# A change to a kernel

A Trainium2 kernel in raw Bass. Each change is traced through the code before it is run; then its result is given, and at the end why.

## The inputs

From the reference program:

~~~python
kernel_name = 'mk_gnn_preln_d2_gnn_r32_10fe89'
~~~

The reference program's inputs, by name, type and shape:

~~~text
x: float32 [50000, 128]
src: int32 [50000]
dst: int32 [50000]
edge_attr_64: float32 [50000, 64]
L0_gnn_Wq: float32 [128, 128]
L0_gnn_bq: float32 [128]
L0_gnn_Wk: float32 [128, 128]
L0_gnn_bk: float32 [128]
L0_gnn_Wv: float32 [128, 128]
L0_gnn_bv: float32 [128]
L0_gnn_Wskip: float32 [128, 128]
L0_gnn_bskip: float32 [128]
L1_gnn_W_kernel: float32 [128, 256]
L1_gnn_W_bias: float32 [256]
L1_gnn_We_kernel: float32 [64, 128]
L1_gnn_We_bias: float32 [128]
~~~

## The kernel

This version passes the check below. Parts that the changes do not touch are left out, as marked.

~~~python
from contextlib import ExitStack
import numpy as np
import concourse.bass as bass
from concourse import mybir
from concourse.alu_op_type import AluOpType as ALU
F32 = mybir.dt.float32
BF16 = mybir.dt.bfloat16
I32 = mybir.dt.int32
ACT = mybir.ActivationFunctionType
AX_X = mybir.AxisListType.X
N, D, E, HEADS, DE = 50000, 128, 50000, 4, 64
CH = D // HEADS
NODES = 100
TILES = N // NODES
WIN = 128
B = 10
BATCHES = TILES // B
PAIRS = B // 2
BH = B * HEADS
EPS = 1e-5
BIG = 3.0e38
SCALE = 1.0 / float(np.sqrt(CH))
ROWS = 125
EROWS = E // ROWS
TG = TILES // ROWS
RSQRT_BITS = float(0x5F3759DF)
NEWTON = 3
N_IDX, N_SEG, N_STAT, N_TILE, N_MID, N_FIN = 4, 3, 5 + 3 * NEWTON, 3 * PAIRS, 4, 4 * PAIRS
N_OUT = 3 * PAIRS
class Batch:
    def __init__(self, off, i=None):
        self.off, self.i = off, i
    def plus(self, n):
        return Batch(self.off + n, self.i)
    @property
    def par(self):
        return self.off % 2
    @property
    def known(self):
        return self.i is None
    def count(self, per, n):
        return self.off * per + n if self.known else self.i * (2 * per) + (self.off * per + n)
    def half(self, per, n):
        return (self.off // 2) * per + n if self.known else self.i * per + ((self.off // 2) * per + n)
def wait(eng, sem, value):
    if isinstance(value, int) and value <= 0:
        return
    eng.wait_ge(sem, value)
def pairs_ahead(k, j):
    return k.plus(j // PAIRS), j % PAIRS
def exists(k):
    return not k.known or 0 <= k.off < BATCHES
def steps(eng, body, first, last):
    inner = first + 3
    rounds = (last - 2 - inner) // 2
    for n in range(first, inner):
        body(Batch(n))
    with eng.Fori(0, rounds) as i:
        for n in (inner, inner + 1):
            body(Batch(n, i))
    for n in range(inner + 2 * rounds, last + 1):
        body(Batch(n))
def build(nc, x, edges, ea, Wq, bq, Wk, bk, Wv, bv, Ws, bs, W1, b1, We, be, out):
    x1 = nc.dram_tensor("x1_rows", (N, D), F32, kind="Internal").ap()
    starts_dram = nc.dram_tensor("window_starts", (TG, ROWS), I32, kind="Internal").ap()
    with ExitStack() as ctx:
        def sb(name, shape, dt=F32):
            return ctx.enter_context(nc.sbuf_tensor("sb_" + name, shape, dt))
        def bank(name):
            return ctx.enter_context(nc.psum_tensor("ps_" + name, [128, 512], F32))
        def sem(name):
            return ctx.enter_context(nc.semaphore(name))
# ... lines 73 to 112 left out
        xn = sb("xn", [NODES, 2, B, D])
        xs = sb("xs", [128, 2, B, D])
        st = sb("st", [128, 2, 2 * B, 6])
        ssum = sb("ssum", [128, 2 * B])
        sdif = sb("sdif", [128, 2 * B])
        svar = sb("svar", [128, 2 * B])
        sd2 = sb("sd2", [128, 2 * B])
        sv2 = sb("sv2", [128, 2 * B])
        var = sb("var", [128, 2 * B])
        guess = sb("guess", [128, 2, 2 * B], I32)
        nwt = sb("nwt", [128, 2, 2 * B])
        rstd = sb("rstd", [128, 2, 2 * B])
        shift = sb("shift", [128, 2, 2 * B])
# ... lines 126 to 128 left out
        qkv = sb("qkv", [128, 2, B, 3 * D])
# ... lines 130 to 135 left out
        xsk = sb("xsk", [NODES, 2, B, D])
        den = sb("den", [NODES, 2, HEADS])
        rden = sb("rden", [NODES, 2, HEADS])
        att = sb("att", [NODES, 2, D])
        xo = sb("xo", [NODES, 2, B, D])
        eaw = sb("eaw", [128, 2, B, 128])
        aggT = sb("aggT", [128, 2, 3, NODES])
        yself = sb("yself", [NODES, 2, D])
        deg = sb("deg", [NODES, 2, 1])
# ... lines 145 to 160 left out
        class Layer:
            def __init__(self, n):
                def s(name):
                    return sem(f"L{n}_{name}")
                self.win = [s("win_loaded0"), s("win_loaded1")]
                self.xn = [s("nodes_loaded0"), s("nodes_loaded1")]
                self.ea = [s("edge_feat_loaded0"), s("edge_feat_loaded1")]
                self.gat = [s("gathered0"), s("gathered1")]
                self.stored = [s("stored0"), s("stored1")]
                self.idx = s("idx_step")
                self.turned_idx = s("idx_turned")
                self.cols = s("gather_cols_ready")
                self.member = s("member_built")
                self.stat = s("stat_step")
                self.seg = s("segment_step")
                self.spread = s("rows_spread")
                self.shift = s("shift_ready")
                self.relu = s("relu_done")
                self.hT = s("h_turned")
                self.hT_sb = s("h_turned_copied")
                self.mT = s("member_turned")
                self.mT_sb = s("member_turned_copied")
                self.qkv = s("qkv_ready")
                self.qkv_sb = s("qkv_copied")
                self.dv = s("skip_and_qe_ready")
                self.tile = s("tile_step")
                self.aT = s("alpha_turned")
                self.maxT = s("max_turned")
                self.mid = s("mid_step")
                self.exp = s("exp_done")
                self.agg = s("agg_ready")
                self.fin = s("fin_step")
        L0, L1 = Layer(0), Layer(1)
# ... lines 194 to 196 left out
        def _(sp):
# ... lines 198 to 218 left out
            def windows(k):
                p = k.par
                wait(sp, L0.idx, k.plus(-2).count(N_IDX, 2))
                sp.wait_ge(starts_in, 16)
                for t in range(B):
                    start = sp.value_load(starts[0:1, bass.ds(k.count(B, t), 1)], min_val=0, max_val=E - WIN)
                    sp.dma_start(rows_i[t:t + 1, p, :],
                                 edges[bass.ds(start, WIN), :].rearrange("(o e) two -> o (e two)", o=1)
                                 ).then_inc(L0.win[p], 16)
            def features(k):
                p = k.par
                wait(sp, L1.agg, k.plus(-2).count(B, B))
                sp.wait_ge(starts_in, 16)
                for t in range(B):
                    start = sp.value_load(starts[0:1, bass.ds(k.count(B, t), 1)], min_val=0, max_val=E - WIN)
                    sp.dma_start(eaw[:, p, t, 0:DE], ea[bass.ds(start, WIN), :]).then_inc(L1.ea[p], 16)
            def nodes(L, k, table):
                p = k.par
                wait(sp, L.tile, k.plus(-2).count(N_TILE, N_TILE))
                wait(sp, L.relu, k.plus(-2).count(2 * B, 2 * B))
                rows = table[bass.ds(k.count(B * NODES, 0), B * NODES), :]
                sp.dma_start(xn[:, p, :, :], rows.rearrange("(t n) d -> n t d", n=NODES)).then_inc(L.xn[p], 16)
            def store(L, k, table, done_sem, per):
                p = k.par
                sp.wait_ge(done_sem, k.count(per, per))
                rows = table[bass.ds(k.count(B * NODES, 0), B * NODES), :]
                sp.dma_start(rows.rearrange("(t n) d -> n t d", n=NODES), xo[:, p, :, :]).then_inc(L.stored[p], 16)
            def step(L, table, to, done, per, k):
                if exists(k.plus(1)):
                    nodes(L, k.plus(1), table)
                    if L is L1:
                        features(k.plus(1))
                if L is L0 and exists(k.plus(3)):
                    windows(k.plus(3))
                if exists(k.plus(-1)):
                    store(L, k.plus(-1), to, done, per)
# ... lines 255 to 259 left out
            for p in range(2):
                sp.wait_ge(L0.stored[p], 16 * (BATCHES // 2))
            nodes(L1, Batch(0), x1)
            features(Batch(0))
# ... lines 264 to 267 left out
        def _(pool):
            pool.memset(ones[:], 1.0).then_inc(const_made, 1)
            pool.memset(ident[:], 0.0).then_inc(const_made, 1)
            pool.memset(rep[:], 0.0).then_inc(const_made, 1)
            pool.iota(iota[:], pattern=[[1, NODES]], base=0, channel_multiplier=0,
                      allow_small_or_imprecise_dtypes=True).then_inc(const_made, 1)
            pool.iota(n0tab[:], pattern=[[B * NODES, BATCHES]], base=0, channel_multiplier=NODES,
                      allow_small_or_imprecise_dtypes=True).then_inc(const_made, 1)
            pool.iota(thr[:], pattern=[[ROWS * NODES, TG]], base=0, channel_multiplier=NODES,
                      allow_small_or_imprecise_dtypes=True).then_inc(const_made, 1)
            pool.wait_ge(const_made, 6)
            pool.affine_select(out=ident[:], in_=ident[:], compare_op=ALU.not_equal, fill=1.0, base=0,
                               pattern=[[-1, 128]], channel_multiplier=1).then_inc(const_made, 1)
            pool.affine_select(out=rep[:].rearrange("p (t h) -> p t h", h=HEADS),
                               in_=rep[:].rearrange("p (t h) -> p t h", h=HEADS),
                               compare_op=ALU.not_equal, fill=1.0, base=0,
                               pattern=[[-1, B], [0, HEADS]], channel_multiplier=1).then_inc(const_made, 1)
            pool.wait_ge(search, 4)
            for g in range(TG):
                pool.indirect_dma_start(out=row_e[:, g, :], out_offset=None, in_=dst_rows,
                                        in_offset=bass.IndirectOffsetOnAxis(ap=row_i[:, g:g + 1], axis=0)
                                        ).then_inc(rows_gather, 16)
            def gathers(L, k, table):
                p = k.par
                pool.wait_ge(L.cols, k.count(1, 1))
                for t in range(B):
                    if t % 2 == 0:
                        wait(pool, L.relu, k.plus(-2).count(2 * B, 2 * t + 4))
                        pool.wait_ge(const_made, 8)
                    pool.indirect_dma_start(out=xs[:, p, t, :], out_offset=None, in_=table,
                                            in_offset=bass.IndirectOffsetOnAxis(ap=src_idx[:, p, t:t + 1], axis=0)
                                            ).then_inc(L.gat[p], 16)
            steps(pool, lambda k: gathers(L0, k, x), 0, BATCHES - 1)
            for p in range(2):
                pool.wait_ge(L0.stored[p], 16 * (BATCHES // 2))
            steps(pool, lambda k: gathers(L1, k, x1), 0, BATCHES - 1)
        @block.vector
        def _(dve):
# ... lines 306 to 309 left out
            dve.memset(bmsg[:], 0.0).then_inc(zeroed, 1)
            dve.memset(st[:], 0.0).then_inc(zeroed, 1)
            dve.memset(hT[:], 0.0).then_inc(zeroed, 1)
            dve.memset(alpha[:], 0.0).then_inc(zeroed, 1)
# ... lines 314 to 321 left out
            for g in range(TG):
                ins = dve.tensor_scalar(cmp1[:, g, :], ps_misc[0:ROWS, 0:EROWS], thr[:, g:g + 1], None, ALU.is_lt)
            ins.then_inc(search, 1)
            dve.wait_ge(search, 2)
            dve.tensor_reduce(cnt1[:], cmp1[:], AX_X, ALU.add).then_inc(search, 1)
            dve.wait_ge(search, 3)
            dve.tensor_scalar(row_f[:], cnt1[:], -1.0, 0.0, ALU.add, ALU.max)
            dve.tensor_scalar(row_i[:], cnt1[:], -1.0, 0.0, ALU.add, ALU.max).then_inc(search, 1)
            dve.wait_ge(rows_gather, 16 * TG)
            for g in range(TG):
                ins = dve.tensor_scalar(cmp2[:, g, :], row_e[:, g, 1::2], thr[:, g:g + 1], None, ALU.is_lt)
            ins.then_inc(search, 1)
            dve.wait_ge(search, 5)
            dve.tensor_reduce(cnt2[:], cmp2[:], AX_X, ALU.add).then_inc(search, 1)
            dve.wait_ge(search, 6)
            dve.scalar_tensor_tensor(lo_f[:], row_f[:], float(ROWS), cnt2[:], ALU.mult, ALU.add).then_inc(search, 1)
            dve.wait_ge(search, 7)
            dve.tensor_scalar(st_f[:], lo_f[:], float(E - WIN), None, ALU.min).then_inc(search, 1)
            dve.wait_ge(starts_turned, 1)
            dve.tensor_copy(st_i[:], ps_misc[0:TG, 0:ROWS]).then_inc(search, 1)
# ... lines 342 to 344 left out
            dve.wait_ge(bias_step, 1)
            dve.tensor_tensor(bres[:, 0, :], flat, bpart[:, 0, :], ALU.subtract).then_inc(bias_step, 1)
            dve.wait_ge(bias_step, 2)
            dve.tensor_copy(bpart[:, 1, :], bres[:, 0, :]).then_inc(bias_step, 1)
            dve.wait_ge(bias_step, 3)
            dve.tensor_tensor(bres[:, 1, :], bres[:, 0, :], bpart[:, 1, :], ALU.subtract).then_inc(bias_step, 1)
            dve.wait_ge(bias_step, 4)
            dve.tensor_copy(bpart[:, 2, :], bres[:, 1, :]).then_inc(bias_step, 1)
            dve.tensor_tensor(bmsg[:, 0:D], brow[:, 5, :], berow[:], ALU.add).then_inc(bias_step, 1)
            dve.memset(bmsg[:, D:D + 1], 1.0).then_inc(bias_step, 1)
            dve.tensor_copy(w1m[:, 0:D], w1[:, D:2 * D]).then_inc(bias_step, 1)
            def idx_rows(k):
                p = k.par
                dve.wait_ge(L0.win[p], k.half(16 * B, 16 * B))
                wait(dve, L0.turned_idx, k.plus(-2).count(1, 1))
                wait(dve, L0.spread, k.plus(-2).count(1, 1))
                pairs = rows_i[:, p, :].rearrange("b (e two) -> b e two", two=2)
                dve.tensor_copy(rows_f[:, p, 0, :], pairs[:, :, 0]).then_inc(L0.idx, 1)
                dve.tensor_scalar(rows_f[:, p, 1, :], pairs[:, :, 1], n0tab[:, bass.ds(k.count(1, 0), 1)], None,
                                  ALU.subtract).then_inc(L0.idx, 1)
            def idx_cols(k):
                dve.wait_ge(L0.turned_idx, k.count(1, 1))
                cols = bass.ds(k.count(B, 0), B)
                dve.tensor_copy(src_all[:, cols], ps_misc[:, 0:B]).then_inc(L0.idx, 1)
                dve.tensor_copy(drel_all[:, cols], ps_misc[:, B:2 * B]).then_inc(L0.idx, 1)
            def gather_cols(L, k):
                dve.wait_ge(L0.idx, k.count(N_IDX, 3))
                wait(dve, L.gat[k.par], k.half(16 * B, 0))
                dve.tensor_copy(src_idx[:, k.par, :], src_all[:, bass.ds(k.count(B, 0), B)]).then_inc(L.cols, 1)
            def segment_mask(k):
                p = k.par
                dve.wait_ge(L0.spread, k.count(1, 1))
                wait(dve, L0.seg, k.plus(-1).count(N_SEG, N_SEG))
                dve.tensor_copy(drep[:], ps_misc[0:BH, 0:WIN]).then_inc(L0.seg, 1)
                dve.wait_ge(L0.seg, k.count(N_SEG, 1))
                dve.tensor_tensor(dne[:], drep[:, 1:WIN], drep[:, 0:WIN - 1], ALU.not_equal).then_inc(L0.seg, 1)
                dve.wait_ge(L0.seg, k.count(N_SEG, 2))
                dve.tensor_scalar(segm[:, p, 1:WIN], dne[:], -BIG, None, ALU.mult).then_inc(L0.seg, 1)
            def members(L, k, used_sem, used):
                p = k.par
                dve.wait_ge(L0.idx, k.count(N_IDX, 4))
                wait(dve, used_sem, used)
                dve.tensor_tensor(member[:, p, :, :], drel_all[:, bass.ds(k.count(B, 0), B)].unsqueeze(2).to_broadcast([128, B, NODES]),
                                  iota[:].unsqueeze(1).to_broadcast([128, B, NODES]), ALU.is_equal
                                  ).then_inc(L.member, 1)
            def stats(L, k):
                p = k.par
                dve.wait_ge(L.xn[p], k.half(16, 16))
                dve.wait_ge(L.gat[p], k.half(16 * B, 16 * B))
                wait(dve, L.stat, k.plus(-1).count(N_STAT, N_STAT))
                for t in range(B):
                    dve.bn_stats(st[0:NODES, p, t, :], xn[:, p, t, :])
                    ins = dve.bn_stats(st[:, p, B + t, :], xs[:, p, t, :])
                ins.then_inc(L.stat, 1)
                dve.wait_ge(L.stat, k.count(N_STAT, 1))
                wait(dve, L.shift, k.plus(-1).count(1, 1))
                dve.tensor_tensor(ssum[:], st[:, p, :, 1], st[:, p, :, 4], ALU.add)
                dve.tensor_tensor(sdif[:], st[:, p, :, 1], st[:, p, :, 4], ALU.subtract)
                dve.tensor_tensor(svar[:], st[:, p, :, 2], st[:, p, :, 5], ALU.add).then_inc(L.stat, 1)
                dve.wait_ge(L.stat, k.count(N_STAT, 2))
                dve.scalar_tensor_tensor(sd2[:], sdif[:], 0.25, sdif[:], ALU.mult, ALU.mult)
                dve.tensor_scalar(sv2[:], svar[:], 1.0 / D, EPS, ALU.mult, ALU.add).then_inc(L.stat, 1)
                dve.wait_ge(L.stat, k.count(N_STAT, 3))
                dve.tensor_tensor(var[:], sd2[:], sv2[:], ALU.add).then_inc(L.stat, 1)
                dve.wait_ge(L.stat, k.count(N_STAT, 4))
                dve.tensor_scalar(guess[:, 0, :], var[:].bitcast(I32), -0.5, RSQRT_BITS, ALU.mult, ALU.add
                                  ).then_inc(L.stat, 1)
                for n in range(NEWTON):
                    y = guess[:, n % 2, :].bitcast(F32)
                    y_new = guess[:, (n + 1) % 2, :].bitcast(F32) if n < NEWTON - 1 else rstd[:, p, :]
                    dve.wait_ge(L.stat, k.count(N_STAT, 5 + 3 * n))
                    dve.tensor_tensor(nwt[:, 0, :], y, y, ALU.mult).then_inc(L.stat, 1)
                    dve.wait_ge(L.stat, k.count(N_STAT, 6 + 3 * n))
                    dve.scalar_tensor_tensor(nwt[:, 1, :], nwt[:, 0, :], -0.5, var[:], ALU.mult, ALU.mult
                                             ).then_inc(L.stat, 1)
                    dve.wait_ge(L.stat, k.count(N_STAT, 7 + 3 * n))
                    if n == NEWTON - 1:
                        wait(dve, L.relu, k.plus(-2).count(2 * B, 2 * B))
                    dve.scalar_tensor_tensor(y_new, nwt[:, 1, :], 1.5, y, ALU.add, ALU.mult).then_inc(L.stat, 1)
                dve.wait_ge(L.stat, k.count(N_STAT, N_STAT))
                dve.scalar_tensor_tensor(shift[:, p, :], ssum[:], -0.5, rstd[:, p, :], ALU.mult, ALU.mult
                                         ).then_inc(L.shift, 1)
            def segment_max(k):
                p = k.par
                dve.wait_ge(L0.aT, k.count(1, 1))
                wait(dve, L0.maxT, k.plus(-1).count(1, 1))
                dve.tensor_tensor_scan(fmax[:], segm[:, p, 0:WIN], ps_misc[0:BH, 0:WIN], -BIG, ALU.add, ALU.max
                                       ).then_inc(L0.mid, 1)
                dve.wait_ge(L0.mid, k.count(N_MID, 1))
                dve.tensor_tensor_scan(smax[:, ::-1], segm[:, p, 1:WIN + 1][:, ::-1], fmax[:, ::-1], -BIG,
                                       ALU.add, ALU.max).then_inc(L0.mid, 1)
            def below_max(k):
                p = k.par
                dve.wait_ge(L0.maxT, k.count(1, 1))
                wait(dve, L0.exp, k.plus(-1).count(1, 1))
                dve.tensor_tensor(dl[:], alpha[:, p, 0:BH], ps_misc[:, 0:BH], ALU.subtract).then_inc(L0.mid, 1)
            def weigh(k):
                p = k.par
                dve.wait_ge(L0.exp, k.count(1, 1))
                wait(dve, L0.agg, k.plus(-2).count(PAIRS, PAIRS))
                split = dict(h=HEADS)
                dve.tensor_tensor(vw[:, p, :, 0:D].rearrange("e t (h c) -> e t h c", **split),
                                  qkv[:, p, :, 2 * D:3 * D].rearrange("e t (h c) -> e t h c", **split),
                                  vw[:, p, :, D:D + HEADS].unsqueeze(3).to_broadcast([128, B, HEADS, CH]),
                                  ALU.mult).then_inc(L0.mid, 1)
            def pair_scores(k, j):
                p = k.par
                dve.wait_ge(L0.dv, k.count(PAIRS, j + 1))
                dve.wait_ge(L0.qkv_sb, k.count(B, 2 * j + 2))
                wait(dve, L0.tile, k.count(N_TILE, 3 * j))
                t2 = slice(2 * j, 2 * j + 2)
                dve.tensor_tensor(prod[:], ps_dv[:, 2 * D:4 * D].rearrange("e (t c) -> e t c", t=2),
                                  qkv[:, p, t2, D:2 * D], ALU.mult).then_inc(L0.tile, 1)
                if j == 0:
                    wait(dve, L0.fin, k.plus(-2).count(N_FIN, N_FIN))
                dve.tensor_tensor(xsk[:, p, t2, :], xn[:, p, t2, :],
                                  ps_dv[0:NODES, 0:2 * D].rearrange("e (t c) -> e t c", t=2), ALU.add
                                  ).then_inc(L0.tile, 1)
                dve.wait_ge(L0.tile, k.count(N_TILE, 3 * j + 1))
                if j == 0:
                    wait(dve, L0.mid, k.plus(-2).count(N_MID, 3))
                dve.tensor_reduce(alpha[:, p, 2 * HEADS * j:2 * HEADS * (j + 1)],
                                  prod[:].rearrange("e t (h c) -> e (t h) c", h=HEADS), AX_X, ALU.add
                                  ).then_inc(L0.tile, 1)
            def pair_out(k, j):
                p = k.par
                t2 = slice(2 * j, 2 * j + 2)
                dve.wait_ge(L0.agg, k.count(PAIRS, j + 1))
                a = ps_agg[0:NODES, 0:2 * (D + 4)].rearrange("n (t c) -> n t c", t=2)
                wait(dve, L0.fin, k.count(N_FIN, 4 * j))
                dve.tensor_scalar(den[:], a[:, :, D:D + HEADS], 1e-16, None, ALU.add).then_inc(L0.fin, 1)
                dve.wait_ge(L0.fin, k.count(N_FIN, 4 * j + 1))
                dve.reciprocal(rden[:], den[:]).then_inc(L0.fin, 1)
                dve.wait_ge(L0.fin, k.count(N_FIN, 4 * j + 2))
                dve.tensor_tensor(att[:].rearrange("n t (h c) -> n t h c", h=HEADS),
                                  a[:, :, 0:D].rearrange("n t (h c) -> n t h c", h=HEADS),
                                  rden[:].unsqueeze(3).to_broadcast([NODES, 2, HEADS, CH]), ALU.mult
                                  ).then_inc(L0.fin, 1)
                dve.wait_ge(L0.fin, k.count(N_FIN, 4 * j + 3))
                if j == 0:
                    wait(dve, L0.stored[p], k.half(16, 0))
                    dve.wait_ge(L0.tile, k.count(N_TILE, N_TILE))
                dve.tensor_tensor(xo[:, p, t2, :], att[:], xsk[:, p, t2, :], ALU.add).then_inc(L0.fin, 1)
            def step0(k):
                this, prev, nxt, nxt2 = (exists(k.plus(n)) for n in (0, -1, 1, 2))
                if this:
                    segment_mask(k)
                if nxt2:
                    idx_rows(k.plus(2))
                    idx_cols(k.plus(2))
                    gather_cols(L0, k.plus(2))
                if prev:
                    pair_scores(k.plus(-1), PAIRS - 1)
                    segment_max(k.plus(-1))
                if this:
                    pair_scores(k, 0)
                if prev:
                    below_max(k.plus(-1))
                if nxt:
                    stats(L0, k.plus(1))
                if this:
                    pair_scores(k, 1)
                if prev:
                    weigh(k.plus(-1))
                    pair_out(k.plus(-1), 0)
                if this:
                    pair_scores(k, 2)
                if prev:
                    pair_out(k.plus(-1), 1)
                    pair_out(k.plus(-1), 2)
                if this:
                    pair_scores(k, 3)
                if prev:
                    pair_out(k.plus(-1), 3)
                    pair_out(k.plus(-1), 4)
                if nxt:
                    members(L0, k.plus(1), L0.agg, k.plus(-1).count(PAIRS, PAIRS))
            for n in range(2):
                idx_rows(Batch(n))
                idx_cols(Batch(n))
                gather_cols(L0, Batch(n))
            members(L0, Batch(0), L0.agg, 0)
            stats(L0, Batch(0))
            steps(dve, step0, 0, BATCHES)
            def pair1(k, j):
                p, q = k.par, (k.par * PAIRS + j) % 2
                t2 = slice(2 * j, 2 * j + 2)
                dve.wait_ge(L1.qkv, k.count(B, 2 * j + 2))
                a = ps_self[q][0:NODES, 0:2 * D].rearrange("n (t c) -> n t c", t=2)
                m = ps_msg[q][0:NODES, 0:2 * (D + 4)].rearrange("n (t c) -> n t c", t=2)
                wait(dve, L1.tile, k.count(3 * PAIRS, 3 * j))
                dve.tensor_tensor(yself[:], xn[:, p, t2, :], a, ALU.add).then_inc(L1.tile, 1)
                dve.tensor_scalar(deg[:], m[:, :, D:D + 1], 1.0, None, ALU.max).then_inc(L1.tile, 1)
                dve.wait_ge(L1.tile, k.count(3 * PAIRS, 3 * j + 2))
                if j == 0:
                    wait(dve, L1.stored[p], k.half(16, 0))
                for t in range(2):
                    ins = dve.scalar_tensor_tensor(xo[:, p, 2 * j + t, :], m[:, t, 0:D], deg[:, t, :],
                                                   yself[:, t, :], ALU.mult, ALU.add)
                ins.then_inc(L1.tile, 1)
            def step1(k):
                nxt, nxt2 = (exists(k.plus(n)) for n in (1, 2))
                if nxt2:
                    gather_cols(L1, k.plus(2))
                pair1(k, 0)
                pair1(k, 1)
                if nxt:
                    stats(L1, k.plus(1))
                pair1(k, 2)
                if nxt:
                    members(L1, k.plus(1), L1.agg, k.plus(-1).count(B, B))
                pair1(k, 3)
                pair1(k, 4)
            for p in range(2):
                dve.wait_ge(L0.stored[p], 16 * (BATCHES // 2))
            for n in range(2):
                gather_cols(L1, Batch(n))
            members(L1, Batch(0), L1.agg, 0)
            stats(L1, Batch(0))
            steps(dve, step1, 0, BATCHES - 1)
        @block.scalar
        def _(act):
            def relu_pair(L, k, j, freed_sem, freed):
                p, q = k.par, (k.par * PAIRS + j) % 2
                if j == 0:
                    act.wait_ge(L.shift, k.count(1, 1))
                wait(act, freed_sem, freed)
                for t in range(2):
# ... lines 573 to 579 left out
            def copy_hT(k, j):
                q = (k.par * PAIRS + j) % 2
                act.wait_ge(L0.hT, k.count(PAIRS, j + 1))
                wait(act, L0.dv, k.count(PAIRS, j - 1))
                src = ps_hT[q][:, :].rearrange("c (t s n) -> c t s n", t=2, s=2)
                nc.scalar.copy(hT[:, q, :, 0, 0:NODES], src[:, :, 0, 0:NODES])
                nc.scalar.copy(hT[:, q, :, 1, :], src[:, :, 1, :]).then_inc(L0.hT_sb, 1)
            def copy_qkv(k, j):
                p = k.par
                for t in range(2 * j, 2 * j + 2):
                    act.wait_ge(L0.qkv, k.count(B, t + 1))
                    if t == 0:
                        wait(act, L0.mid, k.plus(-2).count(N_MID, 4))
                    nc.scalar.copy(qkv[:, p, t, :], ps_qkv[t % 2][:, 0:3 * D]).then_inc(L0.qkv_sb, 1)
            def copy_memberT(k, g):
                t, n = 4 * g, min(4, B - 4 * g)
                act.wait_ge(L0.mT, k.count(3, g + 1))
                if g == 0:
                    wait(act, L0.dv, k.plus(-1).count(PAIRS, PAIRS))
                nc.scalar.copy(memberT[:, t:t + n, :],
                               ps_mT[0:NODES, 0:n * WIN].rearrange("n (t e) -> n t e", e=WIN)).then_inc(L0.mT_sb, 1)
            def exps(k):
                p = k.par
                act.wait_ge(L0.mid, k.count(N_MID, 3))
                wait(act, L0.agg, k.plus(-2).count(PAIRS, PAIRS))
                nc.scalar.activation(vw[:, p, :, D:D + HEADS], dl[:].rearrange("e (t h) -> e t h", h=HEADS),
                                     ACT.Exp, scale=SCALE).then_inc(L0.exp, 1)
            def step0(k):
                this, prev = exists(k), exists(k.plus(-1))
                for j in range(PAIRS):
                    ahead, a = pairs_ahead(k, j + 2)
                    if exists(ahead) and (this or a >= 2):
                        relu_pair(L0, ahead, a, L0.hT, ahead.count(PAIRS, a - 1))
                    if this and j == 0:
                        copy_memberT(k, 0)
                    ahead, a = pairs_ahead(k, j + 1)
                    if exists(ahead) and (this or a >= 1):
                        copy_hT(ahead, a)
                    if this and j == 0:
                        copy_memberT(k, 1)
                    if this:
                        copy_qkv(k, j)
                    if this and j == 0:
                        copy_memberT(k, 2)
                    if prev and j == 1:
                        exps(k.plus(-1))
# ... lines 626 to 630 left out
            def copy_agg(k, t):
                act.wait_ge(L1.agg, k.count(B, t + 1))
                wait(act, L1.qkv, k.count(B, t - 1))
                nc.scalar.copy(aggT[:, t % 2, :, :],
                               ps_t1[t % 2][:, 0:3 * NODES].rearrange("c (s n) -> c s n", s=3)
                               ).then_inc(L1.hT_sb, 1)
            def step1(k):
                for j in range(PAIRS):
                    ahead, a = pairs_ahead(k, j + 2)
                    if exists(ahead):
                        relu_pair(L1, ahead, a, L1.agg, ahead.count(B, 2 * a - 2))
                    ahead, a = pairs_ahead(k, j + 1)
                    if exists(ahead):
                        copy_agg(ahead, 2 * a)
                        copy_agg(ahead, 2 * a + 1)
# ... lines 646 to 663 left out
            def turn_idx(k):
                p = k.par
                pe.wait_ge(L0.idx, k.count(N_IDX, 2))
                wait(pe, L0.idx, k.plus(-1).count(N_IDX, N_IDX))
                wait(pe, L0.seg, k.plus(-2).count(N_SEG, 1))
                wait(pe, L0.mid, k.plus(-4).count(N_MID, 3))
                pe.wait_ge(const_made, 8)
                nc.tensor.transpose(ps_misc[:, 0:B], rows_f[:, p, 0, :], ident[0:B, 0:B])
                nc.tensor.transpose(ps_misc[:, B:2 * B], rows_f[:, p, 1, :], ident[0:B, 0:B]
                                    ).then_inc(L0.turned_idx, 1)
            def spread_rows(k):
                wait(pe, L0.mid, k.plus(-2).count(N_MID, 3))
                pe.wait_ge(L0.idx, k.plus(1).count(N_IDX, N_IDX) if exists(k.plus(1)) else
                           k.count(N_IDX, N_IDX))
                nc.tensor.matmul(ps_misc[0:BH, 0:WIN], rep[:], rows_f[:, k.par, 1, :], start=True, stop=True
                                 ).then_inc(L0.spread, 1)
            def turn_members(k, g):
                p, t = k.par, 4 * g
                if g == 0:
                    pe.wait_ge(L0.member, k.count(1, 1))
                wait(pe, L0.mT_sb, k.count(3, g))
                for n in range(min(4, B - t)):
                    last = nc.tensor.transpose(ps_mT[0:NODES, n * WIN:(n + 1) * WIN], member[:, p, t + n, :], ident[:])
                last.then_inc(L0.mT, 1)
            def turn_h(k, j):
                q = (k.par * PAIRS + j) % 2
                pe.wait_ge(L0.relu, k.count(2 * B, 4 * j + 4))
                wait(pe, L0.hT_sb, k.count(PAIRS, j - 1))
                out4 = ps_hT[q][:, :].rearrange("c (t s n) -> c t s n", t=2, s=2)
                for t in range(2):
                    nc.tensor.transpose(out4[:, t, 0, 0:NODES], hn[:, q, t, :], ident[0:NODES, 0:NODES])
                    last = nc.tensor.transpose(out4[:, t, 1, :], hs[:, q, t, :], ident[:])
                last.then_inc(L0.hT, 1)
# ... lines 697 to 725 left out
            def turn_alpha(k):
                pe.wait_ge(L0.tile, k.count(N_TILE, N_TILE))
                pe.wait_ge(L0.seg, k.plus(1).count(N_SEG, 1) if exists(k.plus(1)) else
                           k.count(N_SEG, 1))
                if exists(k.plus(3)):
                    pe.wait_ge(L0.idx, k.plus(3).count(N_IDX, N_IDX))
                nc.tensor.transpose(ps_misc[:, 0:WIN], alpha[:, k.par, :], ident[:]).then_inc(L0.aT, 1)
            def turn_max(k):
                pe.wait_ge(L0.mid, k.count(N_MID, 2))
                pe.wait_ge(const_made, 8)
                nc.tensor.transpose(ps_misc[:, 0:BH], smax[:], ident[0:BH, 0:BH]).then_inc(L0.maxT, 1)
            def aggregate(k, j):
                p = k.par
                pe.wait_ge(L0.mid, k.count(N_MID, 4))
                wait(pe, L0.fin, k.count(N_FIN, 4 * j - 1))
                for t in range(2):
                    last = nc.tensor.matmul(ps_agg[0:NODES, t * (D + 4):(t + 1) * (D + 4)],
                                            member[:, p, 2 * j + t, :], vw[:, p, 2 * j + t, :],
                                            start=True, stop=True)
                last.then_inc(L0.agg, 1)
            def step0(k):
                this, prev = exists(k), exists(k.plus(-1))
                if this:
                    spread_rows(k)
                for j in range(PAIRS):
                    behind, a = pairs_ahead(k, j - 1)
                    if exists(behind) and (this or j == 0):
                        skip_and_qe(behind, a)
                    if this and j == 0:
                        turn_members(k, 0)
                        if exists(k.plus(2)):
                            turn_idx(k.plus(2))
                    ahead, a = pairs_ahead(k, j + 1)
                    if this and exists(ahead):
                        turn_h(ahead, a)
                    if this and j == 0:
                        turn_members(k, 1)
                    if this:
                        project(k, j)
                    if this and j == 0:
                        turn_members(k, 2)
                    if prev:
                        if j == 0:
                            turn_alpha(k.plus(-1))
                        if j == 1:
                            turn_max(k.plus(-1))
                        for n in ((), (), (0,), (1, 2), (3, 4))[j]:
                            aggregate(k.plus(-1), n)
# ... lines 774 to 789 left out
            def project1(k, t):
                j, q = t // 2, (k.par * PAIRS + t // 2) % 2
                pe.wait_ge(L1.hT_sb, k.count(B, t + 1))
                if t % 2 == 0:
                    wait(pe, L1.tile, k.count(3 * PAIRS, 3 * (j - 1)))
                a = ps_self[q][0:NODES, (t % 2) * D:(t % 2 + 1) * D]
                nc.tensor.matmul(a, aggT[:, t % 2, 0, :], w1[:, 0:D], start=True, stop=False)
                nc.tensor.matmul(a, ones_b[:, 0:NODES], bsplit[:, 4 * D:5 * D], start=False, stop=True)
                m = ps_msg[q][0:NODES, (t % 2) * (D + 4):(t % 2 + 1) * (D + 4)]
                nc.tensor.matmul(m, aggT[:, t % 2, 1, :], w1m[:], start=True, stop=False)
                nc.tensor.matmul(m, aggT[:, t % 2, 2, :], weaug[:], start=False, stop=True).then_inc(L1.qkv, 1)
            def step1(k):
                for j in range(PAIRS):
                    ahead, a = pairs_ahead(k, j + 1)
                    for t in range(2):
                        project1(k, 2 * j + t)
                        if exists(ahead):
                            turn_and_sum(ahead, 2 * a + t)
# ... lines 808 to 810 left out
_ORDER = ["x", "edges", "edge_attr_64", "L0_gnn_Wq", "L0_gnn_bq", "L0_gnn_Wk", "L0_gnn_bk", "L0_gnn_Wv", "L0_gnn_bv",
          "L0_gnn_Wskip", "L0_gnn_bskip", "L1_gnn_W_kernel", "L1_gnn_W_bias", "L1_gnn_We_kernel", "L1_gnn_We_bias"]
def kernel(**inputs):
    import concourse.bacc as bacc
    from concourse.bass_utils import run_bass_kernel_spmd
    arrays = {n: np.ascontiguousarray(v) for n, v in inputs.items()}
    arrays["edges"] = np.stack([arrays.pop("src"), arrays.pop("dst")], axis=1)
    nc = bacc.Bacc("TRN2", target_bir_lowering=False, num_devices=1)
    ins = {f"in_{n}": arrays[n] for n in _ORDER}
    args = [nc.dram_tensor(n, a.shape, mybir.dt.from_np(a.dtype), kind="ExternalInput").ap() for n, a in ins.items()]
    out = nc.dram_tensor("out_rows", (N, D), F32, kind="ExternalOutput").ap()
    build(nc, *args, out)
    r = run_bass_kernel_spmd(nc, [ins], core_ids=[0])
    return r.results[0]["out_rows"]
~~~

## The check

Each version is built for the chip and then run in the instruction-level simulator with its race detector on. The run must end, and the outputs must be finite and agree with the reference within bounds. A version can fail by a data race, a semaphore race, a deadlock, NaN or inf, wrong values, a read of memory that it has not written, or a refusal by the build. The simulator fills memory that was never written with NaN and refuses most reads of bytes that still belong to an earlier tile.

## Change 1, to the kernel above

~~~diff
--- before.py
+++ after.py
@@ -25,7 +25,7 @@
 TG = TILES // ROWS
 RSQRT_BITS = float(0x5F3759DF)
 NEWTON = 3
-N_IDX, N_SEG, N_STAT, N_TILE, N_MID, N_FIN = 4, 3, 5 + 3 * NEWTON, 3 * PAIRS, 4, 4 * PAIRS
+N_IDX, N_SEG, N_STAT, N_TILE, N_MID, N_FIN = 4, 3, 4 + 3 * NEWTON, 3 * PAIRS, 4, 4 * PAIRS
 N_OUT = 3 * PAIRS
 class Batch:
     def __init__(self, off, i=None):
@@ -171,6 +171,7 @@
                 self.turned_idx = s("idx_turned")
                 self.cols = s("gather_cols_ready")
                 self.member = s("member_built")
+                self.bn = s("bn_stats_done")
                 self.stat = s("stat_step")
                 self.seg = s("segment_step")
                 self.spread = s("rows_spread")
@@ -387,43 +388,62 @@
                 dve.tensor_tensor(member[:, p, :, :], drel_all[:, bass.ds(k.count(B, 0), B)].unsqueeze(2).to_broadcast([128, B, NODES]),
                                   iota[:].unsqueeze(1).to_broadcast([128, B, NODES]), ALU.is_equal
                                   ).then_inc(L.member, 1)
-            def stats(L, k):
+            def source_stats(L, k, first, last):
+                p = k.par
+                if first == 0:
+                    dve.wait_ge(L.gat[p], k.half(16 * B, 16 * B))
+                    wait(dve, L.stat, k.plus(-2).count(N_STAT, 1))
+                for t in range(first, last):
+                    ins = dve.bn_stats(st[:, p, B + t, :], xs[:, p, t, :])
+                if last == B:
+                    ins.then_inc(L.bn, 1)
+            def node_stats(L, k):
                 p = k.par
                 dve.wait_ge(L.xn[p], k.half(16, 16))
-                dve.wait_ge(L.gat[p], k.half(16 * B, 16 * B))
-                wait(dve, L.stat, k.plus(-1).count(N_STAT, N_STAT))
                 for t in range(B):
-                    dve.bn_stats(st[0:NODES, p, t, :], xn[:, p, t, :])
-                    ins = dve.bn_stats(st[:, p, B + t, :], xs[:, p, t, :])
-                ins.then_inc(L.stat, 1)
-                dve.wait_ge(L.stat, k.count(N_STAT, 1))
-                wait(dve, L.shift, k.plus(-1).count(1, 1))
-                dve.tensor_tensor(ssum[:], st[:, p, :, 1], st[:, p, :, 4], ALU.add)
-                dve.tensor_tensor(sdif[:], st[:, p, :, 1], st[:, p, :, 4], ALU.subtract)
-                dve.tensor_tensor(svar[:], st[:, p, :, 2], st[:, p, :, 5], ALU.add).then_inc(L.stat, 1)
-                dve.wait_ge(L.stat, k.count(N_STAT, 2))
-                dve.scalar_tensor_tensor(sd2[:], sdif[:], 0.25, sdif[:], ALU.mult, ALU.mult)
-                dve.tensor_scalar(sv2[:], svar[:], 1.0 / D, EPS, ALU.mult, ALU.add).then_inc(L.stat, 1)
-                dve.wait_ge(L.stat, k.count(N_STAT, 3))
-                dve.tensor_tensor(var[:], sd2[:], sv2[:], ALU.add).then_inc(L.stat, 1)
-                dve.wait_ge(L.stat, k.count(N_STAT, 4))
-                dve.tensor_scalar(guess[:, 0, :], var[:].bitcast(I32), -0.5, RSQRT_BITS, ALU.mult, ALU.add
-                                  ).then_inc(L.stat, 1)
-                for n in range(NEWTON):
-                    y = guess[:, n % 2, :].bitcast(F32)
-                    y_new = guess[:, (n + 1) % 2, :].bitcast(F32) if n < NEWTON - 1 else rstd[:, p, :]
-                    dve.wait_ge(L.stat, k.count(N_STAT, 5 + 3 * n))
-                    dve.tensor_tensor(nwt[:, 0, :], y, y, ALU.mult).then_inc(L.stat, 1)
-                    dve.wait_ge(L.stat, k.count(N_STAT, 6 + 3 * n))
-                    dve.scalar_tensor_tensor(nwt[:, 1, :], nwt[:, 0, :], -0.5, var[:], ALU.mult, ALU.mult
-                                             ).then_inc(L.stat, 1)
-                    dve.wait_ge(L.stat, k.count(N_STAT, 7 + 3 * n))
-                    if n == NEWTON - 1:
+                    ins = dve.bn_stats(st[0:NODES, p, t, :], xn[:, p, t, :])
+                ins.then_inc(L.bn, 1)
+            def stat_step(L, k, n):
+                p = k.par
+                if n == 0:
+                    dve.wait_ge(L.bn, k.count(2, 2))
+                    wait(dve, L.shift, k.plus(-1).count(1, 1))
+                    dve.tensor_tensor(ssum[:], st[:, p, :, 1], st[:, p, :, 4], ALU.add)
+                    dve.tensor_tensor(sdif[:], st[:, p, :, 1], st[:, p, :, 4], ALU.subtract)
+                    dve.tensor_tensor(svar[:], st[:, p, :, 2], st[:, p, :, 5], ALU.add).then_inc(L.stat, 1)
+                    return
+                dve.wait_ge(L.stat, k.count(N_STAT, n))
+                if n == 1:
+                    dve.scalar_tensor_tensor(sd2[:], sdif[:], 0.25, sdif[:], ALU.mult, ALU.mult)
+                    dve.tensor_scalar(sv2[:], svar[:], 1.0 / D, EPS, ALU.mult, ALU.add).then_inc(L.stat, 1)
+                elif n == 2:
+                    dve.tensor_tensor(var[:], sd2[:], sv2[:], ALU.add).then_inc(L.stat, 1)
+                elif n == 3:
+                    dve.tensor_scalar(guess[:, 0, :], var[:].bitcast(I32), -0.5, RSQRT_BITS, ALU.mult, ALU.add
+                                      ).then_inc(L.stat, 1)
+                elif n < N_STAT:
+                    m = (n - 4) // 3
+                    y = guess[:, m % 2, :].bitcast(F32)
+                    if (n - 4) % 3 == 0:
+                        dve.tensor_tensor(nwt[:, 0, :], y, y, ALU.mult).then_inc(L.stat, 1)
+                    elif (n - 4) % 3 == 1:
+                        dve.scalar_tensor_tensor(nwt[:, 1, :], nwt[:, 0, :], -0.5, var[:], ALU.mult, ALU.mult
+                                                 ).then_inc(L.stat, 1)
+                    elif m < NEWTON - 1:
+                        dve.scalar_tensor_tensor(guess[:, (m + 1) % 2, :].bitcast(F32), nwt[:, 1, :], 1.5, y,
+                                                 ALU.add, ALU.mult).then_inc(L.stat, 1)
+                    else:
                         wait(dve, L.relu, k.plus(-2).count(2 * B, 2 * B))
-                    dve.scalar_tensor_tensor(y_new, nwt[:, 1, :], 1.5, y, ALU.add, ALU.mult).then_inc(L.stat, 1)
-                dve.wait_ge(L.stat, k.count(N_STAT, N_STAT))
-                dve.scalar_tensor_tensor(shift[:, p, :], ssum[:], -0.5, rstd[:, p, :], ALU.mult, ALU.mult
-                                         ).then_inc(L.shift, 1)
+                        dve.scalar_tensor_tensor(rstd[:, p, :], nwt[:, 1, :], 1.5, y,
+                                                 ALU.add, ALU.mult).then_inc(L.stat, 1)
+                else:
+                    dve.scalar_tensor_tensor(shift[:, p, :], ssum[:], -0.5, rstd[:, p, :], ALU.mult, ALU.mult
+                                             ).then_inc(L.shift, 1)
+            def all_stats(L, k):
+                source_stats(L, k, 0, B)
+                node_stats(L, k)
+                for n in range(N_STAT + 1):
+                    stat_step(L, k, n)
             def segment_max(k):
                 p = k.par
                 dve.wait_ge(L0.aT, k.count(1, 1))
@@ -466,57 +486,73 @@
                 dve.tensor_reduce(alpha[:, p, 2 * HEADS * j:2 * HEADS * (j + 1)],
                                   prod[:].rearrange("e t (h c) -> e (t h) c", h=HEADS), AX_X, ALU.add
                                   ).then_inc(L0.tile, 1)
-            def pair_out(k, j):
+            def out_step(k, j, n):
                 p = k.par
                 t2 = slice(2 * j, 2 * j + 2)
-                dve.wait_ge(L0.agg, k.count(PAIRS, j + 1))
                 a = ps_agg[0:NODES, 0:2 * (D + 4)].rearrange("n (t c) -> n t c", t=2)
-                wait(dve, L0.fin, k.count(N_FIN, 4 * j))
-                dve.tensor_scalar(den[:], a[:, :, D:D + HEADS], 1e-16, None, ALU.add).then_inc(L0.fin, 1)
-                dve.wait_ge(L0.fin, k.count(N_FIN, 4 * j + 1))
-                dve.reciprocal(rden[:], den[:]).then_inc(L0.fin, 1)
-                dve.wait_ge(L0.fin, k.count(N_FIN, 4 * j + 2))
-                dve.tensor_tensor(att[:].rearrange("n t (h c) -> n t h c", h=HEADS),
-                                  a[:, :, 0:D].rearrange("n t (h c) -> n t h c", h=HEADS),
-                                  rden[:].unsqueeze(3).to_broadcast([NODES, 2, HEADS, CH]), ALU.mult
-                                  ).then_inc(L0.fin, 1)
-                dve.wait_ge(L0.fin, k.count(N_FIN, 4 * j + 3))
-                if j == 0:
-                    wait(dve, L0.stored[p], k.half(16, 0))
-                    dve.wait_ge(L0.tile, k.count(N_TILE, N_TILE))
-                dve.tensor_tensor(xo[:, p, t2, :], att[:], xsk[:, p, t2, :], ALU.add).then_inc(L0.fin, 1)
+                if n == 0:
+                    dve.wait_ge(L0.agg, k.count(PAIRS, j + 1))
+                wait(dve, L0.fin, k.count(N_FIN, 4 * j + n))
+                if n == 0:
+                    dve.tensor_scalar(den[:], a[:, :, D:D + HEADS], 1e-16, None, ALU.add).then_inc(L0.fin, 1)
+                elif n == 1:
+                    dve.reciprocal(rden[:], den[:]).then_inc(L0.fin, 1)
+                elif n == 2:
+                    dve.tensor_tensor(att[:].rearrange("n t (h c) -> n t h c", h=HEADS),
+                                      a[:, :, 0:D].rearrange("n t (h c) -> n t h c", h=HEADS),
+                                      rden[:].unsqueeze(3).to_broadcast([NODES, 2, HEADS, CH]), ALU.mult
+                                      ).then_inc(L0.fin, 1)
+                else:
+                    if j == 0:
+                        wait(dve, L0.stored[p], k.half(16, 0))
+                        dve.wait_ge(L0.tile, k.count(N_TILE, N_TILE))
+                    dve.tensor_tensor(xo[:, p, t2, :], att[:], xsk[:, p, t2, :], ALU.add).then_inc(L0.fin, 1)
             def step0(k):
                 this, prev, nxt, nxt2 = (exists(k.plus(n)) for n in (0, -1, 1, 2))
+                def out_and_stats(j, first):
+                    for n in range(4):
+                        if prev:
+                            out_step(k.plus(-1), j, n)
+                        if nxt and first is not None and first + n <= N_STAT:
+                            stat_step(L0, k.plus(1), first + n)
                 if this:
                     segment_mask(k)
                 if nxt2:
                     idx_rows(k.plus(2))
+                if nxt:
+                    source_stats(L0, k.plus(1), 0, 4)
+                if nxt2:
                     idx_cols(k.plus(2))
                     gather_cols(L0, k.plus(2))
                 if prev:
                     pair_scores(k.plus(-1), PAIRS - 1)
+                if nxt:
+                    source_stats(L0, k.plus(1), 4, B)
+                if prev:
                     segment_max(k.plus(-1))
                 if this:
                     pair_scores(k, 0)
                 if prev:
                     below_max(k.plus(-1))
                 if nxt:
-                    stats(L0, k.plus(1))
+                    node_stats(L0, k.plus(1))
+                if prev:
+                    weigh(k.plus(-1))
+                if nxt:
+                    stat_step(L0, k.plus(1), 0)
                 if this:
                     pair_scores(k, 1)
-                if prev:
-                    weigh(k.plus(-1))
-                    pair_out(k.plus(-1), 0)
+                if nxt:
+                    stat_step(L0, k.plus(1), 1)
+                out_and_stats(0, 2)
                 if this:
                     pair_scores(k, 2)
-                if prev:
-                    pair_out(k.plus(-1), 1)
-                    pair_out(k.plus(-1), 2)
+                out_and_stats(1, 6)
+                out_and_stats(2, 10)
                 if this:
                     pair_scores(k, 3)
-                if prev:
-                    pair_out(k.plus(-1), 3)
-                    pair_out(k.plus(-1), 4)
+                out_and_stats(3, None)
+                out_and_stats(4, None)
                 if nxt:
                     members(L0, k.plus(1), L0.agg, k.plus(-1).count(PAIRS, PAIRS))
             for n in range(2):
@@ -524,43 +560,60 @@
                 idx_cols(Batch(n))
                 gather_cols(L0, Batch(n))
             members(L0, Batch(0), L0.agg, 0)
-            stats(L0, Batch(0))
+            all_stats(L0, Batch(0))
             steps(dve, step0, 0, BATCHES)
-            def pair1(k, j):
+            def sum_step(k, j, n):
                 p, q = k.par, (k.par * PAIRS + j) % 2
                 t2 = slice(2 * j, 2 * j + 2)
-                dve.wait_ge(L1.qkv, k.count(B, 2 * j + 2))
                 a = ps_self[q][0:NODES, 0:2 * D].rearrange("n (t c) -> n t c", t=2)
                 m = ps_msg[q][0:NODES, 0:2 * (D + 4)].rearrange("n (t c) -> n t c", t=2)
-                wait(dve, L1.tile, k.count(3 * PAIRS, 3 * j))
-                dve.tensor_tensor(yself[:], xn[:, p, t2, :], a, ALU.add).then_inc(L1.tile, 1)
-                dve.tensor_scalar(deg[:], m[:, :, D:D + 1], 1.0, None, ALU.max).then_inc(L1.tile, 1)
-                dve.wait_ge(L1.tile, k.count(3 * PAIRS, 3 * j + 2))
-                if j == 0:
-                    wait(dve, L1.stored[p], k.half(16, 0))
-                for t in range(2):
-                    ins = dve.scalar_tensor_tensor(xo[:, p, 2 * j + t, :], m[:, t, 0:D], deg[:, t, :],
-                                                   yself[:, t, :], ALU.mult, ALU.add)
-                ins.then_inc(L1.tile, 1)
+                if n == 0:
+                    dve.wait_ge(L1.qkv, k.count(B, 2 * j + 2))
+                    wait(dve, L1.tile, k.count(N_OUT, 3 * j))
+                    dve.tensor_tensor(yself[:], xn[:, p, t2, :], a, ALU.add).then_inc(L1.tile, 1)
+                elif n == 1:
+                    dve.tensor_scalar(deg[:], m[:, :, D:D + 1], 1.0, None, ALU.max).then_inc(L1.tile, 1)
+                else:
+                    dve.wait_ge(L1.tile, k.count(N_OUT, 3 * j + 2))
+                    if j == 0:
+                        wait(dve, L1.stored[p], k.half(16, 0))
+                    for t in range(2):
+                        ins = dve.scalar_tensor_tensor(xo[:, p, 2 * j + t, :], m[:, t, 0:D], deg[:, t, :],
+                                                       yself[:, t, :], ALU.mult, ALU.add)
+                    ins.then_inc(L1.tile, 1)
             def step1(k):
                 nxt, nxt2 = (exists(k.plus(n)) for n in (1, 2))
+                def sums(j, first):
+                    for n in range(3):
+                        sum_step(k, j, n)
+                        if nxt and first is not None:
+                            stat_step(L1, k.plus(1), first + n)
                 if nxt2:
                     gather_cols(L1, k.plus(2))
-                pair1(k, 0)
-                pair1(k, 1)
-                if nxt:
-                    stats(L1, k.plus(1))
-                pair1(k, 2)
-                if nxt:
+                if nxt:
+                    source_stats(L1, k.plus(1), 0, 6)
+                sums(0, None)
+                if nxt:
+                    source_stats(L1, k.plus(1), 6, B)
+                sums(1, None)
+                if nxt:
+                    node_stats(L1, k.plus(1))
+                    stat_step(L1, k.plus(1), 0)
+                sums(2, 1)
+                if nxt:
+                    stat_step(L1, k.plus(1), 4)
                     members(L1, k.plus(1), L1.agg, k.plus(-1).count(B, B))
-                pair1(k, 3)
-                pair1(k, 4)
+                sums(3, 5)
+                sums(4, 8)
+                if nxt:
+                    for n in range(11, N_STAT + 1):
+                        stat_step(L1, k.plus(1), n)
             for p in range(2):
                 dve.wait_ge(L0.stored[p], 16 * (BATCHES // 2))
             for n in range(2):
                 gather_cols(L1, Batch(n))
             members(L1, Batch(0), L1.agg, 0)
-            stats(L1, Batch(0))
+            all_stats(L1, Batch(0))
             steps(dve, step1, 0, BATCHES - 1)
         @block.scalar
         def _(act):
~~~

### Trace

1. Hunks in diff order.
 - `N_STAT` goes from 14 to 13.
 - A semaphore `bn` is added to each `Layer`.
 - `stats` becomes `source_stats` (xs into `st[:, p, B+t]`), `node_stats` (xn into `st[0:NODES, p, t]`), `stat_step` (ssum, sdif, svar, sd2, sv2, var, guess, nwt, rstd, shift) and `all_stats`.
 - `pair_out` becomes `out_step` (den, rden, att, xo, ps_agg; `fin`).
 - Layer 0 `step0` on Vector moves source stats early and interleaves the stat steps with the out steps.
 - `pair1` becomes `sum_step` (yself, deg, xo, ps_self, ps_msg; `tile`).
 - Layer 1 `step1` interleaves the stat steps with the sums.
 - Both prologues call `all_stats`.

2. Counts. `stat` rises once for each of n = 0, 1, 2, 3 and once for each of n = 4..12, which makes 13 = 4 + 3*3. n = 13 waits `k.count(13, 13)` and raises `shift`. `bn` rises once in `source_stats` (at `last == B`) and once in `node_stats`, and n = 0 waits `k.count(2, 2)`. Batch 0 waits 2 and batch 4 waits 10. Increments and waits agree.

3. Are the `st` reads safe? The Trainium skill's Vector engine page says the pipeline drain does not make a same-engine read-after-write safe. Here n = 0 waits on both `bn` increments, each on the last instruction of its in-order run. Overwriting `st[:, p]` for batch k waits for `k.plus(-2).count(N_STAT, 1)`, raised by svar, the last reader. For batch 1 the value is -12 and the wait is skipped, since no earlier batch of the same layer reads that half of `st`. `node_stats` follows that wait in program order. Closed.

4. Small buffers. The next batch's ssum, sdif and svar wait for the previous `shift`, which was issued after `stat` had reached 13 for that batch. nwt, guess, var and rstd keep a wait before every read. rstd keeps its `L.relu` wait at n = 12, and the shift write follows it. In `out_step`, each n waits `4*j + n`, the same values as before, and j = 0 keeps the `stored` and `tile` waits. `sum_step` waits `3*j` and `3*j + 2` of `N_OUT` = 15, also unchanged. No hazard here.

5. Layer 0, early source stats: can `source_stats(k+1, 0, 4)` block something that the gathers need? `gathers(k+1)` waits `cols(k+1)`, raised in Vector step k-1, and all relus of k-1. The last of those is in Scalar step k-1 at j = 2, freed by `turn_h(k-1, 2)` in Tensor step k-1 at j = 1. The `turn_alpha(k-2)` ahead of it waits on `tile`, `seg` and `idx` work of Vector step k-1. The printed lines need nothing from Vector step k. `node_stats(k+1)` needs `nodes(k+1)`, which waits for `tile` of k-1 to be full; `pair_scores(k-1, 4)` comes before it. No cycle.

6. Layer 0, late shift. `out_and_stats(0, 2)`, `(1, 6)` and `(2, 10)` issue n = 2..5, 6..9 and 10..13. So `shift(k+1)` follows `out_step(k-1, 2, 3)`, which needs `aggregate(k-1, 2)` in Tensor step k at j = 3. Scalar waits for `shift(k+1)` in `relu_pair(L0, k+1, 0)`, also at j = 3. Does Tensor j = 3 need anything Scalar does from there on? `turn_h(k, 4)` needs the 20 relu increments and hT copies of pairs 0..2, and `copy_hT(k, 3)` and `copy_qkv(k, 2)` are in Scalar j = 2. `project` and `skip_and_qe` are partly left out, so their exact waits stay open. The printed lines show no cycle.

7. Layer 1, order on Vector in `step1(k)`: `sums(0)`, `sums(1)`, `node_stats`, n = 0; `sums(2, 1)` issues n = 1, 2, 3; then n = 4 and `members`; `sums(3, 5)` issues 5, 6, 7; `sums(4, 8)` issues 8, 9, 10; the tail `range(11, N_STAT + 1)` issues 11, 12, 13. All of 0..13 appear once. n = 13, which raises `shift(k+1)`, is issued after all of `sum_step(k, 4, *)`. Previously it came before `pair1(k, 2)`. What does sum 4 need, and who waits for the shift?

8. Follow k = 0. `sum_step(0, 4, 0)` has `dve.wait_ge(L1.qkv, k.count(B, 2 * j + 2))`, value 10. The tenth increment comes from `project1(0, 9)`, which waits `L1.hT_sb` at `k.count(B, t + 1)` = 10. That is raised by `copy_agg(0, 9)`.

9. On Scalar, `step1(0)` at j = 3 first takes `pairs_ahead(k, 5)`, giving batch 1, a = 0, and calls `relu_pair(L1, Batch(1), 0, ...)`. Its printed lines are `if j == 0: act.wait_ge(L.shift, k.count(1, 1))`, value 2. Only afterwards does it take `pairs_ahead(k, 4)` and call `copy_agg(0, 8)` and `copy_agg(0, 9)`.

10. The cycle is closed: Scalar waits for `L1.shift` >= 2 before `copy_agg(0, 8)`; Vector raises it only after sum 4 of batch 0; sum 4 waits for `L1.qkv` >= 10; Tensor needs `hT_sb` of 9 and 10 from those same copies. Could another line lift `hT_sb`? In the printed code only `copy_agg` increments `L1.hT_sb`. The prologue in the left-out lines would have to cover pair 0 alone, because j = 0 of the loop starts at pair 1. `L1.shift` rises only at n = 13, once per batch, and `all_stats(L1, Batch(0))` gives just 1.

11. Did sums 0..3 have the same trouble? `sum_step(0, 3, 0)` needs `qkv` 8, so `copy_agg(0, 7)`, in Scalar j = 2 ahead of the blocked wait. Vector therefore gets through sum 3 and n = 7, then stops at sum 4. Every L1 batch with a successor has this shape, and it does not depend on timing.

12. Remaining places. No new operand kind or buffer appears. The early source stats in layer 1 need relus of k-1, completed by Scalar step k-1 at j = 2, so they add no cycle of their own.

13. Weighing: layer 0 shows no race in its printed lines. The layer 1 shift placement blocks at the first batch on every schedule. The forecast is a hang in which Scalar, Vector and Tensor wait on each other.

Verdict before the run: it deadlocks (chance of passing: 3 in 100).

### Result

The version deadlocked.

~~~text
DeadlockException: Deadlock detected!
simulate(): machine quiescent with 5 timeline(s) still parked — deadlock:
  Core 0: ACT waits for DVE, DVE waits for PE, PE waits for ACT.
  The program has branches, so an instruction said to be still to come may never run.
  Core 0: ACT is stuck at I-6969 (EventSemaphore, just before kernel.py:627): L1_shift_ready (Sem164) is 1 and must be >= 2. DVE I-5393 (TensorScalarPtr, kernel.py:440) would add 1, but comes 10 instructions after I-5376, where DVE is stuck; 6 more instructions would add to it.
  Core 0: DVE is stuck at I-5376 (EventSemaphore, just before kernel.py:573): L1_qkv_ready (Sem170) is 8 and must be >= 10. PE I-9114 (Matmult, kernel.py:853) would add 1, but comes 4 instructions after I-9110, where PE is stuck; 71 more instructions would add to it.
  Core 0: PE is stuck at I-9110 (EventSemaphore, just before kernel.py:849): L1_h_turned_copied (Sem167) is 8 and must be >= 9. ACT I-6976 (TensorCopy, kernel.py:687) would add 1, but comes 6 instructions after I-6969, where ACT is stuck; 71 more instructions would add to it.
  Core 0: PL is stuck at I-10385 (FusedRegOps, just before kernel.py:298): L1_gather_cols_ready (Sem158) is 3 and must be >= 4. DVE I-5396 (TensorCopy, kernel.py:374) would add 1, but comes 12 instructions after I-5376, where DVE is stuck; 4 more instructions would add to it.
  ... the rest is left out
~~~

## Trying a fix

Step 10 found this cycle. `L1_shift_ready` is 1 of 2 with ACT parked, `L1_qkv_ready` 8 of 10 with DVE parked, and `L1_h_turned_copied` 8 of 9 with PE parked. The repair must issue n = 13 before `sum_step(k, 4, 0)`.

~~~diff
--- before.py
+++ after.py
@@ -605,8 +605,8 @@
                     members(L1, k.plus(1), L1.agg, k.plus(-1).count(B, B))
                 sums(3, 5)
-                sums(4, 8)
-                if nxt:
-                    for n in range(11, N_STAT + 1):
+                if nxt:
+                    for n in range(8, N_STAT + 1):
                         stat_step(L1, k.plus(1), n)
+                sums(4, None)
             for p in range(2):
                 dve.wait_ge(L0.stored[p], 16 * (BATCHES // 2))
~~~

Steps 8 to 13 now follow sum 3, which needs only `qkv` 8, a value the run reached. Their waits cover Vector's own steps and the relus of batch k-1, so `shift` rises before Vector needs `qkv` 10. Steps 0 to 13 still appear once each. Layer 0 ran through, since both engines in the cycle stand in layer 1. The remaining risk is a race later in layer 1 or wrong values, which the stop could have hidden. Chance of passing: 93 in 100.

The patched version passed the check.

The pass confirms that issuing n = 13 before sum 4 breaks the cycle, in the simulator only, since the patched version was not run on a chip. The patch cures the fault and gives up the interleaving of n = 8, 9 and 10 with sum 4; starting the stat steps earlier might keep more of it. The forecast's "both engines in the cycle" is wrong: Scalar, Vector and Tensor form it.

## Why change 1 failed

The rule is that an increment must not stand, in its queue, behind a wait that depends on it. It follows from the in-order queues traced in steps 8 to 10. Before the change `stats(L1, k.plus(1))` stood ahead of `pair1(k, 2)`, so the shift was raised before Vector asked for `qkv` 10.

A chip would be harmed too (not run): the Trainium skill's debugging-hangs page names unsatisfiable semaphore waits as a cause of hangs.

The trace in hindsight. Steps 7 to 10 decided it, and they hold: they placed n = 13 behind sum 4 and followed the waits round the three engines. Step 11's claim that Vector passes sum 3 and stops at sum 4 is confirmed by `qkv` standing at 8.

Step 6 rested partly on the left-out `project` and `skip_and_qe`, and said so. The failing run reached Layer 1, and the patched version passed with the Layer 0 interleaving unchanged, so that doubt is settled for the simulator. Step 10's remark on the prologue also touched left-out lines; `hT_sb` at 8 agrees with it.

To carry over. When work for the next batch is spread between steps of the current one, find the engine that waits for its last increment and list what that engine still owes the current batch behind that wait. The increment must be issued before any instruction that needs that owed work.
